# A change to a kernel

A Trainium2 kernel in raw Bass. Each change is traced through the code before it is run; then its result is given, and at the end why.

## The inputs

From the reference program:

~~~python
kernel_name = 'mk_adj_resnorm_d2_adj_r2_90fb25'
~~~

The reference program's inputs, by name, type and shape:

~~~text
x: float32 [64, 128, 128]
adj: float32 [128, 128]
L0_gnn_Wg0: float32 [128, 128]
L0_gnn_bg0: float32 [128]
L0_gnn_Wg1: float32 [128, 128]
L0_gnn_bg1: float32 [128]
L0_gnn_Wih: float32 [4, 512, 128]
L0_gnn_Whh: float32 [4, 512, 128]
L0_gnn_bih: float32 [4, 512]
L0_gnn_bhh: float32 [4, 512]
L1_gnn_W: float32 [128, 384]
~~~

## The kernel

This version passes the check below. Parts that the changes do not touch are left out, as marked.

~~~python
from contextlib import ExitStack
import concourse.bass as bass
from concourse import mybir
ALU = mybir.AluOpType
ACT = mybir.ActivationFunctionType
AX_X = mybir.AxisListType.X
F32 = mybir.dt.float32
F32R = mybir.dt.float32r
BF16 = mybir.dt.bfloat16
BATCH, STEPS, DIM = 64, 128, 128
P = 128
GB = 4
GROUPS = BATCH // GB
HEADS = 4
HEAD_DIM = DIM // HEADS
MAX_SKIP = 4
# ... lines 17 to 21 left out
WINDOWS = {p: STEPS // p for p in range(2, MAX_SKIP + 1)}
# ... lines 23 to 25 left out
def gates_of(step):
    return (GATE_I, GATE_G, GATE_O) if step == 0 else (GATE_F, GATE_I, GATE_G, GATE_O)
class Job:
    def __init__(self, p, pair, step, side, number, gates, later, turn, gates_of_last, distance, unsplit, unsplit_then, final):
        self.p, self.pair, self.step, self.side = p, pair, step, side
# ... lines 31 to 34 left out
        self.before = number - (distance - 1 + unsplit_then)
LAST_PAIR = {p: PAIRS[p] - 1 for p in PAIRS}
START = {2: (2, 6, 0)}
for _p in range(3, MAX_SKIP + 1):
# ... lines 39 to 44 left out
def body_jobs(p, pair):
    last = isinstance(pair, int) and pair == LAST_PAIR[p]
    final = last and p == MAX_SKIP
    after = (p + 1, 0) if last else (p, pair + 1)
    order = [(p, pair, step, side) for step in range(1, p - 1) for side in range(2)]
    order.append((p, pair, p - 1, 0))
    if not final:
        order.append((*after, 0, 0))
    order.append((p, pair, p - 1, 1))
    if not final:
        order.append((*after, 0, 1))
    place = {(0, 0): -3, (0, 1): -1}
    if p == 2 and isinstance(pair, int) and pair == 0:
# ... lines 58 to 62 left out
    for n, (p_, pair_, step, side) in enumerate(order):
        distance = n - place[step - 1, side] if step > 0 else 1
        jobs.append(Job(p_, pair_, step, side, pair * (2 * p) + (jobs0 + n), pair * (8 * (p - 1) + 6) + (gates0 + gates),
                        pair * (2 * (p - 1)) + (later0 + later), n % 2, gates_of_last, distance,
                        unsplit, unsplit_at.get((step - 1, side), 0), final))
        if step > 0:
            place[step, side], unsplit_at[step, side] = n, unsplit
            later += 1
        if p_ == MAX_SKIP and step == p_ - 1:
            unsplit += 1
        gates_of_last = len(gates_of(step))
        gates += gates_of_last
    return jobs
def reach(engine, semaphore, count):
    if not isinstance(count, int) or count > 0:
        engine.wait_ge(semaphore, count)
def build(nc, x, adj, Wg0, bg0, Wg1, bg1, Wih, Whh, bih, bhh, Wqkv, out):
    x_groups = x.rearrange("(g b) t d -> g t b d", b=GB)
    out_groups = out.rearrange("(g b) t d -> g t b d", b=GB)
    with ExitStack() as ctx:
        def sem(name):
            return ctx.enter_context(nc.semaphore(name))
        def sb(stack, name, shape, dtype=F32):
            return stack.enter_context(nc.sbuf_tensor(name, shape, dtype))
        bank = ctx.enter_context(nc.psum_tensor("bank", [P, 8, 512], F32))
        ident = sb(ctx, "ident", [P, P])
        ident_bf = sb(ctx, "ident_bf", [P, P], BF16)
        mask = sb(ctx, "mask", [P, 1, P], BF16)
# ... lines 91 to 110 stand in the diff
        rstd1 = [sb(ctx, f"rstd1{q}", [P, GB]) for q in range(2)]
# ... lines 112 to 121 stand in the diff
        adj_nat = sb(gcn_mem, "adj_nat", [P, P])
        adjT = sb(gcn_mem, "adjT", [P, P])
        wg0 = sb(gcn_mem, "wg0", [P, DIM])
        wg1 = sb(gcn_mem, "wg1", [P, DIM])
        bg0_rows = sb(gcn_mem, "bg0_rows", [P, DIM])
        bg1_rows = sb(gcn_mem, "bg1_rows", [P, DIM])
        bias0 = sb(gcn_mem, "bias0", [P, 1, DIM])
        bias1 = sb(gcn_mem, "bias1", [P, 1, P])
        raw = state[:].rearrange("k t b -> k (t b)")[:, 0:2 * MAX_SKIP * 4 * P].rearrange(
            "k (w p q r) -> k w p q r", w=2, p=MAX_SKIP, q=4)
        wih_raw, whh_raw = raw[:, 0], raw[:, 1]
        b_raw = sb(gcn_mem, "b_raw", [4 * MAX_SKIP, 2, P])
        b_sum = sb(gcn_mem, "b_sum", [4 * MAX_SKIP, P])
        ax = [sb(gcn_mem, f"ax{q}", [P, GB * STEPS]) for q in range(2)]
        pre0 = [sb(gcn_mem, f"pre0{q}", [P, GB, DIM]) for q in range(2)]
        h0 = [sb(gcn_mem, f"h0{q}", [P, GB, DIM]) for q in range(2)]
        ah = [sb(gcn_mem, f"ah{q}", [P, GB * STEPS]) for q in range(2)]
        pre1 = [sb(gcn_mem, f"pre1{q}", [P, GB * STEPS]) for q in range(2)]
        h1_hi = [sb(gcn_mem, f"h1_hi{q}", [P, GB * STEPS], F32R) for q in range(2)]
        h1_lo = [sb(gcn_mem, f"h1_lo{q}", [P, GB * STEPS], F32R) for q in range(2)]
        gcn_mem.close()
        step_mem = ExitStack()
# ... lines 144 to 146 left out
        cell = [sb(step_mem, f"cell{q}", [P, N]) for q in range(2)]
        cell_tanh = [sb(step_mem, f"cell_tanh{q}", [P, N]) for q in range(2)]
        hid = [sb(step_mem, f"hid{q}", [P, N]) for q in range(2)]
        hid_hi = [sb(step_mem, f"hid_hi{q}", [P, N], F32R) for q in range(2)]
        hid_lo = [sb(step_mem, f"hid_lo{q}", [P, N], F32R) for q in range(2)]
        step_mem.close()
        lstm_mem.close()
        attn_mem = ExitStack()
# ... lines 155 to 162 stand in the diff
        oT = [sb(attn_mem, f"oT{q}", [P, GB * STEPS]) for q in range(2)]
        z = [sb(attn_mem, f"z{q}", [P, GB, DIM]) for q in range(2)]
        res = [sb(attn_mem, f"res{q}", [P, GB, DIM]) for q in range(2)]
        neg_max = [sb(attn_mem, f"neg_max{q}", [P, HEADS]) for q in range(2)]
        den = [sb(attn_mem, f"den{q}", [P, GB * HEADS]) for q in range(2)]
        rden = [sb(attn_mem, f"rden{q}", [P, GB * HEADS, 1]) for q in range(2)]
        stats2 = [sb(attn_mem, f"stats2{q}", [P, GB, 6]) for q in range(2)]
        mv2 = [sb(attn_mem, f"mv2{q}", [P, GB, 2]) for q in range(2)]
        var2 = [sb(attn_mem, f"var2{q}", [P, GB]) for q in range(2)]
        rstd2 = [sb(attn_mem, f"rstd2{q}", [P, GB]) for q in range(2)]
        half_made, var1_done, var2_done = sem("half_made"), sem("var1_done"), sem("var2_done")
        adj_in, gcn_weights_in, lstm_weights_in = sem("adj_in"), sem("gcn_weights_in"), sem("lstm_weights_in")
        qkv_weights_in = sem("qkv_weights_in")
        x_in = [sem(f"x_in{q}") for q in range(2)]
        zeroed, ident_made, ident_bf_made = sem("zeroed"), sem("ident_made"), sem("ident_bf_made")
        prep_pe, adjT_done, prep_dve = sem("prep_pe"), sem("adjT_done"), sem("prep_dve")
        mask_made = sem("mask_made")
        ax_mm, ax_copied, xw_mm, pre0_done, h0_done = (sem(s) for s in ("ax_mm", "ax_copied", "xw_mm", "pre0_done", "h0_done"))
        ah_mm, ah_copied, hw_mm, pre1_done, hi1_done, lo1_done = (
            sem(s) for s in ("ah_mm", "ah_copied", "hw_mm", "pre1_done", "hi1_done", "lo1_done"))
        wT_mm, w_hi_done, w_lo_done = sem("wT_mm"), sem("w_hi_done"), sem("w_lo_done")
        bias_sum, bias_mm, bias_done = sem("bias_sum"), sem("bias_mm"), sem("bias_done")
        gate1_mm, gate1_done, cell1_done, tanh1_done, hid1_done, hid1_hi_done, pass1_done = (
            sem(s) for s in ("gate1_mm", "gate1_done", "cell1_done", "tanh1_done", "hid1_done", "hid1_hi_done", "pass1_done"))
        gate_mm, gate_done = sem("gate_mm"), sem("gate_done")
        in_cell_done, kept_done = sem("in_cell_done"), sem("kept_done")
        cell_done, tanh_done, hid_done, hid_hi_done, job_done = (
# ... lines 190 to 197 stand in the diff
            sem(s) for s in ("oT_done", "o_mm", "rden_done", "scaled_done", "z_done", "bn2_done", "mv2_done", "rstd2_done", "res_done"))
        stored = [sem(f"stored{q}") for q in range(2)]
        s_mm, max_done, exp_done, pT_mm, pT_done, pv_mm = (
            sem(s) for s in ("s_mm", "max_done", "exp_done", "pT_mm", "pT_done", "pv_mm"))
        QUADS = 2 * MAX_SKIP - 1
        quads = [(wih_raw, wih_hi, wih_lo, p) for p in range(MAX_SKIP)] + \
                [(whh_raw, whh_hi, whh_lo, p) for p in range(MAX_SKIP - 1)]
        def columns(buffer, p):
            return buffer[:, 0:WINDOWS[p] * CHUNK[p]].rearrange("k (w b) -> k w b", b=CHUNK[p])
        def window(buffer, j):
            n, p = CHUNK[j.p], j.p
            part = buffer[:, 0:WINDOWS[p] * p, :].rearrange("k (w s) b -> k w s b", s=p)
            return part[:, :, j.step, bass.ds(j.pair * (2 * n) + j.side * n, n)]
        HG_BANK, Q_BANK, K_BANK, O_BANK = 0, 1, 2, 3
        S_BANK, PT_BANK = (4, 5), (6, 7)
        AX_BANK, XW_BANK, AH_BANK, HW_BANK, GATE1_BANK, W_BANK = 0, 1, 2, 3, (4, 5, 6), (7, 4, 5, 6)
        def graph_schedule(engine, body):
            for g in range(4):
                body(g, g % 2)
            with engine.Fori(0, (GROUPS - 4) // 2) as i:
                for side in range(2):
                    body(i * 2 + (4 + side), side)
            for g in range(GROUPS, GROUPS + 4):
                body(g, g % 2)
# ... lines 222 to 228 stand in the diff
            for p in range(2, MAX_SKIP + 1):
                start = 1 if p == 2 else 0
                if start:
                    for j in body_jobs(p, 0):
                        job(j)
                if LAST_PAIR[p] - start > 1:
                    with engine.Fori(start, LAST_PAIR[p]) as pair:
                        for j in body_jobs(p, pair):
# ... lines 237 to 240 left out
                if p == MAX_SKIP:
                    between(-1)
                for n, j in enumerate(body_jobs(p, LAST_PAIR[p])):
                    job(j)
                    if p == MAX_SKIP:
                        between(n)
        def attention_schedule(engine, body, first):
            for g in range(first, 4):
                body(g, g % 2)
            with engine.Fori(0, (GROUPS - 6) // 2) as i:
                for side in range(2):
                    body(i * 2 + (4 + side), side)
            for g in range(GROUPS - 2, GROUPS + 2):
                body(g, g % 2)
        def exists(g):
            return not isinstance(g, int) or 0 <= g < GROUPS
        block = ctx.enter_context(nc.Block())
        @block.sync
        def _(sp):
            sp.dma_start(adj_nat[:], adj).then_inc(adj_in, 16)
            def load_x(g, q):
                reach(sp, ax_mm, g - 1)
                sp.dma_start(xr[q][:], x_groups[g]).then_inc(x_in[q], 16)
            load_x(0, 0)
            sp.dma_start(bg0_rows[:], bg0.partition_broadcast(P)).then_inc(gcn_weights_in, 16)
            sp.dma_start(bg1_rows[:], bg1.partition_broadcast(P)).then_inc(gcn_weights_in, 16)
            load_x(1, 1)
            with sp.Fori(0, GROUPS // 2 - 1) as i:
                for q in range(2):
                    load_x(i * 2 + (2 + q), q)
            def piece_loads(g, q):
                if exists(g + 2):
                    if isinstance(g, int) and g < 0:
                        sp.wait_ge(ax_mm, GROUPS)
                    reach(sp, y_done, g + 1)
                    sp.dma_start(xr[q][:], x_groups[g + 2]).then_inc(x_in[q], 16)
            def piece_keys(g, q):
                if exists(g + 1):
# ... lines 279 to 289 stand in the diff
                    sp.dma_start(out_groups[g - 2], res[q][:]).then_inc(stored[q], 16)
            def body(g, q):
                piece_loads(g, q)
                piece_keys(g, q)
                piece_store(g, q)
            attention_schedule(sp, body, -2)
            for q in range(2):
                sp.wait_ge(stored[q], 16 * GROUPS // 2)
        @block.gpsimd
        def _(pool):
            pool.memset(ident[:], 0.0).then_inc(zeroed, 1)
# ... lines 301 to 311 stand in the diff
                c = columns(cell[j.side], j.p)
                pool.wait_ge(gate_done, j.gates + 1)
                pool.tensor_tensor(c, columns(gate[j.turn][GATE_F], j.p), c, ALU.mult).then_inc(kept_done, 1)
            def gather_state(g, q):
                if not exists(g):
                    return
                reach(pool, hgT_mm, g - 1)
# ... lines 319 to 333 left out
            def between(n):
                if n == -1:
                    pool.wait_ge(hid_done, START[MAX_SKIP][0] + 2 * (MAX_SKIP - 2) + 1)
# ... lines 337 to 352 left out
        def _(pe):
# ... lines 354 to 361 left out
            def product(out_bank, hi, lo, x_hi, x_lo, first, last):
                pe.matmul(out_bank, lo, x_hi, start=first, stop=False)
                pe.matmul(out_bank, hi, x_lo, start=False, stop=False)
                return pe.matmul(out_bank, hi, x_hi, start=False, stop=last)
            def adj_x(g, q):
# ... lines 367 to 369 left out
                reach(pe, ax_copied, g)
                for b in range(GB):
                    mm = pe.matmul(bank[:, AX_BANK, b * P:(b + 1) * P], xr[q][:, b, :], adjT[:], start=True, stop=True)
                mm.then_inc(ax_mm, 1)
            def adj_h(g, q):
# ... lines 375 to 377 left out
                reach(pe, ah_copied, g)
                for b in range(GB):
                    mm = pe.matmul(bank[:, AH_BANK, b * P:(b + 1) * P], h0[q][:, b, :], adjT[:], start=True, stop=True)
                mm.then_inc(ah_mm, 1)
            def times_wg0(g, q):
# ... lines 383 to 385 left out
                reach(pe, pre0_done, g)
                for b in range(GB):
                    mm = pe.matmul(bank[:, XW_BANK, b * P:(b + 1) * P], ax[q][:, b * P:(b + 1) * P], wg0[:], start=True, stop=True)
                mm.then_inc(xw_mm, 1)
            def times_wg1(g, q):
# ... lines 391 to 393 left out
                reach(pe, pre1_done, g)
                pe.matmul(bank[:, HW_BANK, :], wg1[:], ah[q][:], start=True, stop=True).then_inc(hw_mm, 1)
            def pass1_gates(g, q):
                if not exists(g):
                    return
                if isinstance(g, int) and g == 0:
                    pe.wait_ge(w_lo_done, QUADS)
                    pe.wait_ge(bias_done, 1)
# ... lines 402 to 408 stand in the diff
                    raw, p = quads[n][0], quads[n][3]
                    if n == 0:
                        pe.wait_ge(lstm_weights_in, 16 * 4)
                        pe.wait_ge(bias_sum, 1)
                        pe.transpose(bank[:, W_BANK[0], 0:4 * MAX_SKIP], b_sum[:],
                                     ident[0:4 * MAX_SKIP, 0:4 * MAX_SKIP]).then_inc(bias_mm, 1)
                        pe.wait_ge(bias_done, 1)
                    reach(pe, w_lo_done, n - 3)
                    for k in QUARTERS:
                        mm = pe.transpose(bank[:, W_BANK[n % 4], k * P:(k + 1) * P], raw[:, p, k, :], ident[:])
                    mm.then_inc(wT_mm, 1)
# ... lines 420 to 428 left out
            def job(j):
                p = j.p
                whole = isinstance(j.number, int)
                if whole and j.number == 0:
                    pe.wait_ge(pass1_done, 4)
                    pe.wait_ge(pre1_done, GROUPS)
                if whole and j.number == 1:
                    pe.wait_ge(gate1_done, 3 * GROUPS)
                if whole and j.number == 3:
                    pe.wait_ge(pass1_done, GROUPS)
                if j.final and j.step == 1 and j.side == 0:
                    pe.wait_ge(gate_done, j.gates)
                if not (whole and j.number < 2) and not j.final:
                    pe.wait_ge(gate_done, j.gates - j.gates_of_last)
                x_hi, x_lo = (window(s, j) for s in (state_hi, state_lo))
                gates = gates_of(j.step)
                outs = {k: columns(bank[:, (4 if j.final else j.turn * 4) + k, :], p) for k in gates}
# ... lines 446 to 459 stand in the diff
                    return
                pe.wait_ge(hg_done, g + 1)
                reach(pe, x1T_done, g)
                for b in range(GB):
                    mm = pe.transpose(bank[:, HG_BANK, b * P:(b + 1) * P], hg[q][:, b, :], ident[:])
                mm.then_inc(hgT_mm, 1)
            def piece_x1T(g, q):
# ... lines 467 to 469 left out
                for b in range(GB):
                    mm = pe.transpose(bank[:, HG_BANK, b * P:(b + 1) * P], x1[q][:, b, :], ident[:])
                mm.then_inc(x1T_mm, 1)
            def piece_qk(g, q):
                if not exists(g):
                    return
                if isinstance(g, int) and g == 0:
                    pe.wait_ge(qkv_weights_in, 16)
                pe.wait_ge(x1T_done, g + 1)
                reach(pe, scaled_done, g - 2)
                pe.matmul(bank[:, K_BANK, :], wqkv[:, DIM:2 * DIM], x1T[q][:], start=True, stop=True).then_inc(k_mm, 1)
                reach(pe, v_done, g)
                pe.matmul(bank[:, Q_BANK, :], wqkv[:, 0:DIM], x1T[q][:], start=True, stop=True).then_inc(q_mm, 1)
# ... lines 483 to 489 stand in the diff
                mm.then_inc(v_mm, 1)
            def piece_o(g, q):
# ... lines 492 to 498 stand in the diff
            def scores(g, q, b):
                if not exists(g):
                    return
                n = g * GB + b
                if b == 0:
                    pe.wait_ge(k_in[q], g * 32 + (64 - 32 * q))
                reach(pe, exp_done, n - 1)
                if isinstance(g, int) and g == 0 and b == 0:
                    pe.wait_ge(gate_done, ALL_GATES)
# ... lines 508 to 515 stand in the diff
                n = g * GB + b
                pe.wait_ge(exp_done, n + 1)
                reach(pe, pT_done, n - 1)
                for h in range(HEADS):
                    mm = pe.transpose(bank[:, PT_BANK[b % 2], h * P:(h + 1) * P], probs[b % 2][:, h, :], ident[:])
                mm.then_inc(pT_mm, 1)
            def values(g, q, b):
                if not exists(g):
# ... lines 524 to 526 left out
                if b == 0:
                    pe.wait_ge(v_done, g + 1)
                    reach(pe, oT_done, g)
                for h in range(HEADS):
                    rows = slice(h * HEAD_DIM, (h + 1) * HEAD_DIM)
                    mm = pe.matmul(bank[rows, O_BANK, b * P:(b + 1) * P], v[q][:, b, rows], probsT[b % 2][:, h, :],
                                   start=True, stop=True)
                mm.then_inc(pv_mm, 1)
            def between(n):
# ... lines 536 to 539 left out
                if n == 3:
                    piece_hgT(1, 1)
                    piece_qk(0, 0)
                if n == 4:
                    piece_v(0, 0)
            lstm_schedule(pe, job, between)
            def body(g, q):
                r = (q + 1) % 2
                scores(g, q, 0)
                piece_x1T(g + 1, r)
# ... lines 550 to 558 stand in the diff
                piece_v(g + 1, r)
                values(g - 1, r, 3)
                scores(g, q, 3)
                turn_probs(g, 1)
                piece_o(g - 1, r)
                values(g, q, 0)
            attention_schedule(pe, body, 0)
        @block.scalar
        def _(act):
# ... lines 568 to 573 left out
            act.dma_start(whh_raw[:, 0:MAX_SKIP - 1], Whh[1:MAX_SKIP].rearrange("p (q r) k -> r p q k", r=P)).then_inc(
# ... lines 575 to 577 left out
            act.copy(ident_bf[:], ident[:]).then_inc(ident_bf_made, 1)
            def copy_ax(g, q):
# ... lines 580 to 582 left out
                reach(act, xw_mm, g - 1)
                act.copy(ax[q][:], bank[:, AX_BANK, :]).then_inc(ax_copied, 1)
            def relu0(g, q):
# ... lines 586 to 588 left out
                reach(act, ah_mm, g - 1)
                act.activation(h0[q][:], pre0[q][:], ACT.Relu).then_inc(h0_done, 1)
            def copy_ah(g, q):
# ... lines 592 to 594 left out
                reach(act, hw_mm, g - 1)
                act.copy(ah[q][:], bank[:, AH_BANK, :]).then_inc(ah_copied, 1)
            def relu1(g, q):
# ... lines 598 to 600 left out
                reach(act, gate1_mm, (g - 1) * 3)
                act.activation(h1_hi[q][:], pre1[q][:], ACT.Relu).then_inc(hi1_done, 1)
            def pass1_gates(g, q):
                if not exists(g):
                    return
                for n, k in enumerate(gates_of(0)):
                    act.wait_ge(gate1_mm, g * 3 + (n + 1))
                    act.activation(gate1[q][n][:], bank[:, GATE1_BANK[n], :], GATE_FUNCTION[k],
                                   bias=gate_bias[:, k:k + 1]).then_inc(gate1_done, 1)
            def pass1_tanh(g, q):
                if not exists(g):
                    return
                act.wait_ge(cell1_done, g + 1)
                act.activation(cell1_tanh[q][:], cell1[q][:], ACT.Tanh).then_inc(tanh1_done, 1)
            def split_weights(g):
                for n in weight_quads(g):
                    hi, p = quads[n][1], quads[n][3]
                    if n == 0:
                        act.wait_ge(bias_mm, 1)
# ... lines 620 to 626 stand in the diff
                copy_ax(g, q)
                split_weights(g)
                pass1_gates(g - 3, r)
                copy_ah(g - 1, r)
                pass1_tanh(g - 3, r)
                relu0(g, q)
            graph_schedule(act, graph_body)
            def job(j):
                p = j.p
                if not (isinstance(j.number, int) and j.number < 2):
                    act.wait_ge(hid_done, j.number - 1)
                for n, k in enumerate(gates_of(j.step)):
                    act.wait_ge(gate_mm, j.gates + (n + 1))
                    act.activation(columns(gate[j.turn][k], p), columns(bank[:, (4 if j.final else j.turn * 4) + k, :], p), GATE_FUNCTION[k],
                                   bias=gate_bias[:, 4 * (p - 1) + k:4 * (p - 1) + k + 1]).then_inc(gate_done, 1)
                act.wait_ge(cell_done, j.number + 1)
                act.activation(columns(cell_tanh[j.turn], p), columns(cell[j.side], p), ACT.Tanh).then_inc(tanh_done, 1)
            def copy_x1T(g, q):
                if not exists(g):
                    return
# ... lines 647 to 664 stand in the diff
                n = g * GB + b
                act.wait_ge(max_done, n + 1)
                reach(act, pT_mm, n - 1)
                if b == 0:
                    reach(act, rden_done, g - 1)
                for h in range(HEADS):
                    e = act.activation(probs[b % 2][:, h, :], bank[:, S_BANK[b % 2], h * P:(h + 1) * P], ACT.Exp,
                                       bias=neg_max[b % 2][:, h:h + 1], accum_out=den[q][:, b * HEADS + h:b * HEADS + h + 1])
                e.then_inc(exp_done, 1)
            def copy_pT(g, b):
                if not exists(g):
                    return
                n = g * GB + b
                act.wait_ge(pT_mm, n + 1)
                reach(act, pv_mm, n - 1)
                act.copy(probsT[b % 2][:], bank[:, PT_BANK[b % 2], :].rearrange("j (h i) -> j h i", h=HEADS)).then_inc(pT_done, 1)
            def between(n):
# ... lines 682 to 702 stand in the diff
        def _(dve):
            dve.wait_ge(adj_in, 16)
            dve.tensor_scalar(mask[:, 0, :], adj_nat[:], 0.0, MASKED, ALU.is_equal, ALU.mult).then_inc(mask_made, 1)
            dve.wait_ge(prep_pe, 1)
            dve.tensor_copy(adjT[:], bank[:, 0, 0:P]).then_inc(adjT_done, 1)
            dve.wait_ge(prep_pe, 3)
            dve.tensor_copy(bias0[:, 0, :], bank[:, 1, 0:P]).then_inc(prep_dve, 1)
            dve.tensor_copy(bias1[:, 0, :], bank[:, 3, 0:P]).then_inc(prep_dve, 1)
# ... lines 711 to 713 left out
            def add0(g, q):
# ... lines 715 to 717 left out
                reach(dve, h0_done, g - 1)
                dve.tensor_tensor(pre0[q][:], bank[:, XW_BANK, :].rearrange("t (b d) -> t b d", b=GB),
                                  bias0[:].to_broadcast([P, GB, DIM]), ALU.add).then_inc(pre0_done, 1)
            def add1(g, q):
# ... lines 722 to 724 left out
                reach(dve, lo1_done, g - 1)
                dve.tensor_tensor(pre1[q][:].rearrange("k (b t) -> k b t", b=GB),
                                  bank[:, HW_BANK, :].rearrange("k (b t) -> k b t", b=GB),
                                  bias1[:].to_broadcast([P, GB, STEPS]), ALU.add).then_inc(pre1_done, 1)
            def low1(g, q):
# ... lines 730 to 732 left out
                dve.scalar_tensor_tensor(out=h1_lo[q][:], in0=pre1[q][:], scalar=0.0, in1=h1_hi[q][:].bitcast(F32),
                                         op0=ALU.max, op1=ALU.subtract).then_inc(lo1_done, 1)
            def pass1_cell(g, q):
# ... lines 736 to 738 left out
                dve.tensor_tensor(cell1[q][:], gate1[q][0][:], gate1[q][1][:], ALU.mult).then_inc(cell1_done, 1)
            def group_states(buffer, g):
                return buffer[:, :, bass.ds(g * GB, GB)].rearrange("k t b -> k b t")
            def pass1_hidden(g, q):
# ... lines 743 to 746 left out
                dve.tensor_tensor(group_states(state, g), gate1[q][2][:].rearrange("k (b t) -> k b t", b=GB),
                                  cell1_tanh[q][:].rearrange("k (b t) -> k b t", b=GB), ALU.mult).then_inc(hid1_done, 1)
# ... lines 749 to 752 left out
                dve.tensor_copy(group_states(state_hi, g), group_states(state, g)).then_inc(hid1_hi_done, 1)
            def pass1_lo(g, q):
                if not exists(g):
                    return
                dve.wait_ge(hid1_hi_done, g + 1)
                dve.tensor_tensor(group_states(state_lo, g), group_states(state, g), group_states(state_hi, g).bitcast(F32),
                                  ALU.subtract).then_inc(pass1_done, 1)
            def split_weights(g):
# ... lines 761 to 768 stand in the diff
                pass1_hi(g - 4, q)
                low1(g - 2, q)
                pass1_lo(g - 4, q)
                split_weights(g)
                pass1_cell(g - 3, r)
                add0(g, q)
                pass1_hidden(g - 3, r)
            graph_schedule(dve, graph_body)
            def job(j):
# ... lines 778 to 780 left out
                if j.step == 0:
                    dve.wait_ge(gate_done, j.gates + 2)
                    dve.tensor_tensor(c, i_, g_, ALU.mult).then_inc(cell_done, 1)
                else:
                    new = columns(in_cell[j.turn], p)
                    dve.wait_ge(gate_done, j.gates + 3)
                    dve.tensor_tensor(new, i_, g_, ALU.mult).then_inc(in_cell_done, 1)
# ... lines 788 to 790 left out
                if j.step == p - 1:
                    full, hi, lo = (window(s, j) for s in (state, state_hi, state_lo))
                else:
                    full, hi, lo = (columns(s[j.side], p) for s in (hid, hid_hi, hid_lo))
                dve.wait_ge(tanh_done, j.number + 1)
                dve.tensor_tensor(full, o_, columns(cell_tanh[j.turn], p), ALU.mult).then_inc(hid_done, 1)
                if p == MAX_SKIP and j.step == p - 1:
                    return
                dve.wait_ge(hid_done, j.number + 1)
                dve.tensor_copy(hi, full).then_inc(hid_hi_done, 1)
                dve.wait_ge(hid_hi_done, j.split + 1)
                dve.tensor_tensor(lo, full, hi.bitcast(F32), ALU.subtract).then_inc(job_done, 1)
            def maximum(g, b):
# ... lines 804 to 806 left out
                dve.wait_ge(s_mm, n + 1)
                reach(dve, exp_done, n - 1)
                dve.tensor_reduce(neg_max[b % 2][:], bank[:, S_BANK[b % 2], :].rearrange("i (h j) -> i h j", h=HEADS),
# ... lines 810 to 823 left out
            def residual1(g, q):
# ... lines 825 to 827 left out
                dve.wait_ge(x_in[q], g * 8 + (16 - 8 * q) + 16 * (GROUPS // 2))
                reach(dve, x1_done, (g - 1) * GB)
# ... lines 830 to 832 left out
                partial_stats(y[q], stats1[q], bn1_done)
            def norm1(g, q):
                if not exists(g):
                    return
                dve.wait_ge(rstd1_done, g + 1)
                reach(dve, x1_kept, g - 1)
                reach(dve, x1T_mm, g - 1)
# ... lines 840 to 856 stand in the diff
                dve.wait_ge(exp_done, (g + 1) * GB)
                dve.reciprocal(rden[q][:, :, 0], den[q][:]).then_inc(rden_done, 1)
            def residual2(g, q):
                if not exists(g):
                    return
                dve.wait_ge(o_mm, g + 1)
                dve.wait_ge(rden_done, g + 1)
                dve.tensor_tensor(z[q][:].rearrange("t b (h d) -> t (b h) d", h=HEADS),
                                  bank[:, K_BANK, :].rearrange("t (c d) -> t c d", d=HEAD_DIM),
                                  rden[q][:].to_broadcast([P, GB * HEADS, HEAD_DIM]), ALU.mult).then_inc(scaled_done, 1)
                dve.wait_ge(scaled_done, g + 1)
# ... lines 868 to 871 left out
            def norm2(g, q):
# ... lines 873 to 875 left out
                reach(dve, stored[q], g * 8 - 8 * q)
                for b in range(GB):
                    last = dve.tensor_scalar(res[q][:, b, :], z[q][:, b, :], mv2[q][:, b, 0:1], rstd2[q][:, b:b + 1],
                                             ALU.subtract, ALU.mult)
                last.then_inc(res_done, 1)
            def between(n):
                if n == 0:
                    residual1(0, 0)
                    dve.wait_ge(bn1_done, 1)
                    mean_var(0, stats1[0], mv1[0], mv1_done)
                if n == 1:
                    norm1(0, 0)
                if n == 3:
# ... lines 889 to 896 stand in the diff
                r = (q + 1) % 2
                maximum(g, 0)
                reciprocal(g - 1, r)
                residual2(g - 2, q)
# ... lines 901 to 914 stand in the diff
           "L0_gnn_bih", "L0_gnn_bhh", "L1_gnn_W")
def kernel(**inputs):
    import numpy as np
    import concourse.bacc as bacc
    from concourse.bass_utils import run_bass_kernel_spmd
    nc = bacc.Bacc("TRN2", target_bir_lowering=False, num_devices=1)
    arrays, args = {}, []
    for name in _INPUTS:
        a = np.ascontiguousarray(inputs[name])
        arrays[f"in_{name}"] = a
        args.append(nc.dram_tensor(f"in_{name}", a.shape, mybir.dt.from_np(a.dtype), kind="ExternalInput").ap())
    args.append(nc.dram_tensor("out_dram", (BATCH, STEPS, DIM), F32, kind="ExternalOutput").ap())
# ... lines 927 to 929 left out
~~~

## The check

Each version is built for the chip and then run in the instruction-level simulator with its race detector on. The run must end, and the outputs must be finite and agree with the reference within bounds. A version can fail by a data race, a semaphore race, a deadlock, NaN or inf, wrong values, a read of memory that it has not written, or a refusal by the build. The simulator fills memory that was never written with NaN and refuses most reads of bytes that still belong to an earlier tile.

## Change 1, to the kernel above

~~~diff
--- before.py
+++ after.py
@@ -91,20 +91,28 @@
         wqkv = sb(ctx, "wqkv", [P, 3 * DIM])
         xr = [sb(ctx, f"xr{q}", [P, GB, DIM]) for q in range(2)]
         state = sb(ctx, "state", [P, STEPS, BATCH])
-        k_diag = [sb(ctx, f"k_diag{q}", [P, GB, HEADS, STEPS]) for q in range(2)]
         gate_bias = sb(ctx, "gate_bias", [P, 4 * MAX_SKIP])
-        pass1_mem = ExitStack()
-        gate1 = [[sb(pass1_mem, f"gate1{q}{k}", [P, GB * STEPS]) for k in range(3)] for q in range(2)]
-        cell1 = [sb(pass1_mem, f"cell1{q}", [P, GB * STEPS]) for q in range(2)]
-        cell1_tanh = [sb(pass1_mem, f"cell1_tanh{q}", [P, GB * STEPS]) for q in range(2)]
-        pass1_mem.close()
+        k_diag = [sb(ctx, "k_diag0", [P, 2 * GB, HEADS, STEPS], F32R)]
+        def weights(stack, name, p):
+            return sb(stack, f"{name}{p}", [P, 4, P], F32R)
+        early_mem = ExitStack()
+        wih_hi = [weights(early_mem, "wih_hi", p) for p in range(1, MAX_SKIP)]
+        wih_lo = [weights(early_mem, "wih_lo", p) for p in range(1, MAX_SKIP)]
+        whh_hi = [weights(early_mem, "whh_hi", p) for p in range(2, MAX_SKIP)]
+        whh_lo = [weights(early_mem, "whh_lo", p) for p in range(2, MAX_SKIP)]
+        cell1_tanh = [sb(early_mem, f"cell1_tanh{q}", [P, GB * STEPS]) for q in range(2)]
+        cell1 = [sb(early_mem, f"cell1{q}", [P, GB * STEPS]) for q in range(2)]
+        gate1 = [[sb(early_mem, f"gate1{q}{k}", [P, GB * STEPS]) for k in range(3)] for q in range(2)]
+        early_mem.close()
         hg = [sb(ctx, f"hg{q}", [P, GB, STEPS]) for q in range(2)]
         y = [sb(ctx, f"y{q}", [P, GB, DIM]) for q in range(2)]
         x1 = [sb(ctx, f"x1{q}", [P, GB, DIM]) for q in range(2)]
         x1T = [sb(ctx, "x1T0", [P, GB * STEPS])]
-        qT = [sb(ctx, "qT0", [P, GB * STEPS])]
-        kT = [sb(ctx, "kT0", [P, GB, STEPS])]
+        q_hi = [sb(ctx, "q_hi0", [P, GB * STEPS], F32R)]
+        q_lo = [sb(ctx, "q_lo0", [P, GB * STEPS], F32R)]
+        k_parts = [sb(ctx, "k_parts0", [P, 2 * GB, STEPS], F32R)]
         v = [sb(ctx, "v0", [P, GB, DIM])]
+        k_diag.append(sb(ctx, "k_diag1", [P, 2 * GB, HEADS, STEPS], F32R))
         stats1 = [sb(ctx, f"stats1{q}", [P, GB, 6]) for q in range(2)]
         mv1 = [sb(ctx, f"mv1{q}", [P, GB, 2]) for q in range(2)]
         var1 = [sb(ctx, f"var1{q}", [P, GB]) for q in range(2)]
@@ -112,10 +120,10 @@
         minus_half = sb(ctx, "minus_half", [P, GB])
         eps = sb(ctx, "eps", [P, GB])
         lstm_mem = ExitStack()
-        wih_hi = sb(lstm_mem, "wih_hi", [P, MAX_SKIP, 4, P], F32R)
-        wih_lo = sb(lstm_mem, "wih_lo", [P, MAX_SKIP, 4, P], F32R)
-        whh_hi = sb(lstm_mem, "whh_hi", [P, MAX_SKIP - 1, 4, P], F32R)
-        whh_lo = sb(lstm_mem, "whh_lo", [P, MAX_SKIP - 1, 4, P], F32R)
+        wih_hi.append(weights(lstm_mem, "wih_hi", MAX_SKIP))
+        wih_lo.append(weights(lstm_mem, "wih_lo", MAX_SKIP))
+        whh_hi.append(weights(lstm_mem, "whh_hi", MAX_SKIP))
+        whh_lo.append(weights(lstm_mem, "whh_lo", MAX_SKIP))
         state_hi = sb(lstm_mem, "state_hi", [P, STEPS, BATCH], F32R)
         state_lo = sb(lstm_mem, "state_lo", [P, STEPS, BATCH], F32R)
         gcn_mem = ExitStack()
@@ -155,8 +163,9 @@
         ctx.enter_context(attn_mem)
         x1_all = sb(attn_mem, "x1_all", [P, BATCH, DIM])
         x1T.append(sb(attn_mem, "x1T1", [P, GB * STEPS]))
-        qT.append(sb(attn_mem, "qT1", [P, GB * STEPS]))
-        kT.append(sb(attn_mem, "kT1", [P, GB, STEPS]))
+        q_hi.append(sb(attn_mem, "q_hi1", [P, GB * STEPS], F32R))
+        q_lo.append(sb(attn_mem, "q_lo1", [P, GB * STEPS], F32R))
+        k_parts.append(sb(attn_mem, "k_parts1", [P, 2 * GB, STEPS], F32R))
         v.append(sb(attn_mem, "v1", [P, GB, DIM]))
         probs = [sb(attn_mem, f"probs{q}", [P, HEADS, STEPS]) for q in range(2)]
         probsT = [sb(attn_mem, f"probsT{q}", [P, HEADS, STEPS]) for q in range(2)]
@@ -190,8 +199,9 @@
             sem(s) for s in ("cell_done", "tanh_done", "hid_done", "hid_hi_done", "job_done"))
         hg_done, hgT_mm, y_done, bn1_done, mv1_done, rstd1_done, x1_done, x1_kept = (
             sem(s) for s in ("hg_done", "hgT_mm", "y_done", "bn1_done", "mv1_done", "rstd1_done", "x1_done", "x1_kept"))
-        x1T_mm, x1T_done, q_mm, qT_done, k_mm, kT_done, v_mm, v_done = (
-            sem(s) for s in ("x1T_mm", "x1T_done", "q_mm", "qT_done", "k_mm", "kT_done", "v_mm", "v_done"))
+        x1T_mm, x1T_done, q_mm, q_hi_done, q_lo_done, k_mm, k_hi_done, k_lo_done, v_mm, v_done = (
+            sem(s) for s in ("x1T_mm", "x1T_done", "q_mm", "q_hi_done", "q_lo_done", "k_mm", "k_hi_done", "k_lo_done",
+                             "v_mm", "v_done"))
         k_zeroed = sem("k_zeroed")
         k_in = [sem(f"k_in{q}") for q in range(2)]
         oT_done, o_mm, rden_done, scaled_done, z_done, bn2_done, mv2_done, rstd2_done, res_done = (
@@ -222,7 +232,7 @@
         def weight_quads(g):
             if not isinstance(g, int) or g > 2:
                 return ()
-            return ((0, 1), (2, 3, 4), (5, 6))[g]
+            return ((), (0, 1, 2), (3, 4, 5, 6))[g]
         def lstm_schedule(engine, job, between):
             for j in first_jobs():
                 job(j)
@@ -279,11 +289,12 @@
                     r = (q + 1) % 2
                     if isinstance(g, int) and g < 1:
                         sp.wait_ge(k_zeroed, r + 1)
-                    sp.wait_ge(kT_done, g + 2)
+                    sp.wait_ge(k_lo_done, g + 2)
                     reach(sp, s_mm, (g - 1) * GB + GB)
                     for h in range(HEADS):
                         rows = slice(h * HEAD_DIM, (h + 1) * HEAD_DIM)
-                        sp.dma_start(k_diag[r][rows, :, h, :], kT[r][rows, :, :]).then_inc(k_in[r], 16)
+                        sp.dma_start(k_diag[r][rows, :, h, :].bitcast(F32),
+                                     k_parts[r][rows, :, :].bitcast(F32)).then_inc(k_in[r], 16)
             def piece_store(g, q):
                 if exists(g - 2):
                     sp.wait_ge(res_done, g - 1)
@@ -301,11 +312,12 @@
             pool.wait_ge(zeroed, 1)
             pool.affine_select(out=ident[:], in_=ident[:], compare_op=ALU.not_equal, fill=1.0, base=0,
                                pattern=[[-1, P]], channel_multiplier=1).then_inc(ident_made, 1)
-            for q in range(2):
-                pool.memset(k_diag[q][:], 0.0).then_inc(k_zeroed, 1)
+            pool.memset(k_diag[0][:].bitcast(F32), 0.0).then_inc(k_zeroed, 1)
             pool.memset(minus_half[:], -0.5).then_inc(half_made, 1)
             pool.memset(eps[:], EPS).then_inc(half_made, 1)
             pool.wait_ge(half_made, 2)
+            pool.wait_ge(pass1_done, GROUPS)
+            pool.memset(k_diag[1][:].bitcast(F32), 0.0).then_inc(k_zeroed, 1)
             def job(j):
                 if j.step == 0:
                     return
@@ -402,7 +414,7 @@
                 pe.wait_ge(lo1_done, g + 1)
                 reach(pe, gate1_done, g * 3)
                 for n, k in enumerate(gates_of(0)):
-                    product(bank[:, GATE1_BANK[n], :], wih_hi[:, 0, k, :], wih_lo[:, 0, k, :], h1_hi[q][:], h1_lo[q][:], True,
+                    product(bank[:, GATE1_BANK[n], :], wih_hi[0][:, k, :], wih_lo[0][:, k, :], h1_hi[q][:], h1_lo[q][:], True,
                             True).then_inc(gate1_mm, 1)
             def turn_weights(g):
                 for n in weight_quads(g):
@@ -446,14 +458,14 @@
                 for n, k in enumerate(gates):
                     if j.final and not (j.step == 1 and j.side == 0):
                         pe.wait_ge(gate_done, j.gates - j.gates_of_last + n + 1)
-                    mm = product(outs[k], wih_hi[:, p - 1, k, :], wih_lo[:, p - 1, k, :], x_hi, x_lo, True, j.step == 0)
+                    mm = product(outs[k], wih_hi[p - 1][:, k, :], wih_lo[p - 1][:, k, :], x_hi, x_lo, True, j.step == 0)
                     if j.step == 0:
                         mm.then_inc(gate_mm, 1)
                 if j.step > 0:
                     pe.wait_ge(job_done, j.before)
                     h_hi, h_lo = (columns(s[j.side], p) for s in (hid_hi, hid_lo))
                     for k in gates:
-                        product(outs[k], whh_hi[:, p - 2, k, :], whh_lo[:, p - 2, k, :], h_hi, h_lo, False,
+                        product(outs[k], whh_hi[p - 2][:, k, :], whh_lo[p - 2][:, k, :], h_hi, h_lo, False,
                                 True).then_inc(gate_mm, 1)
             def piece_hgT(g, q):
                 if not exists(g):
@@ -483,7 +495,7 @@
             def piece_v(g, q):
                 if not exists(g):
                     return
-                pe.wait_ge(qT_done, g + 1)
+                pe.wait_ge(q_lo_done, g + 1)
                 for b in range(GB):
                     mm = pe.matmul(bank[:, Q_BANK, b * P:(b + 1) * P], x1T[q][:, b * P:(b + 1) * P],
                                    wqkv[:, 2 * DIM:3 * DIM], start=True, stop=True)
@@ -492,7 +504,8 @@
                 if not exists(g):
                     return
                 pe.wait_ge(oT_done, g + 1)
-                reach(pe, kT_done, g + 3 if not isinstance(g, int) else min(g + 3, GROUPS))
+                reach(pe, scaled_done, g)
+                reach(pe, k_lo_done, g + 3 if not isinstance(g, int) else min(g + 3, GROUPS))
                 for b in range(GB):
                     mm = pe.transpose(bank[:, K_BANK, b * P:(b + 1) * P], oT[q][:, b * P:(b + 1) * P], ident[:])
                 mm.then_inc(o_mm, 1)
@@ -508,8 +521,10 @@
                     pe.wait_ge(mask_made, 1)
                     pe.wait_ge(ident_bf_made, 1)
                 out_bank = bank[:, S_BANK[b % 2], :].rearrange("i (h j) -> i h j", h=HEADS)
-                pe.matmul(out_bank, qT[q][:, b * P:(b + 1) * P], k_diag[q][:, b, :, :], start=True, stop=False)
-                pe.matmul(out_bank, ident_bf[:], mask[:].to_broadcast([P, HEADS, P]), start=False, stop=True).then_inc(s_mm, 1)
+                pe.matmul(out_bank, ident_bf[:], mask[:].to_broadcast([P, HEADS, P]), start=True, stop=False)
+                tokens = slice(b * P, (b + 1) * P)
+                product(out_bank, q_hi[q][:, tokens], q_lo[q][:, tokens], k_diag[q][:, b, :, :], k_diag[q][:, GB + b, :, :],
+                        False, True).then_inc(s_mm, 1)
             def turn_probs(g, b):
                 if not exists(g):
                     return
@@ -550,9 +565,9 @@
                 turn_probs(g - 1, 2)
                 values(g - 1, r, 1)
                 scores(g, q, 1)
+                piece_qk(g + 1, r)
                 turn_probs(g - 1, 3)
                 piece_hgT(g + 2, q)
-                piece_qk(g + 1, r)
                 values(g - 1, r, 2)
                 scores(g, q, 2)
                 turn_probs(g, 0)
@@ -620,7 +635,7 @@
                         act.copy(gate_bias[:], bank[:, W_BANK[0], 0:4 * MAX_SKIP]).then_inc(bias_done, 1)
                         act.wait_ge(bias_done, 1)
                     act.wait_ge(wT_mm, n + 1)
-                    act.copy(hi[:, p, :, :], bank[:, W_BANK[n % 4], :].rearrange("k (q r) -> k q r", q=4)).then_inc(w_hi_done, 1)
+                    act.copy(hi[p][:], bank[:, W_BANK[n % 4], :].rearrange("k (q r) -> k q r", q=4)).then_inc(w_hi_done, 1)
             def graph_body(g, q):
                 r = (q + 1) % 2
                 relu1(g - 2, q)
@@ -647,18 +662,29 @@
                 act.wait_ge(x1T_mm, g + 1)
                 reach(act, v_mm, g - 1)
                 act.copy(x1T[q][:], bank[:, HG_BANK, :]).then_inc(x1T_done, 1)
-            def copy_qT(g, q):
+            def high_k(g, q):
+                if not exists(g):
+                    return
+                act.wait_ge(k_mm, g + 1)
+                reach(act, k_in[q], g * 32 - 32 * q)
+                act.copy(k_parts[q][:, 0:GB, :], bank[:, K_BANK, :].rearrange("k (b t) -> k b t", b=GB)).then_inc(k_hi_done, 1)
+            def high_q(g, q):
                 if not exists(g):
                     return
                 act.wait_ge(q_mm, g + 1)
                 reach(act, s_mm, (g - 1) * GB)
-                act.mul(qT[q][:], bank[:, Q_BANK, :], HEAD_DIM ** -0.5).then_inc(qT_done, 1)
-            def copy_kT(g, q):
-                if not exists(g):
-                    return
-                act.wait_ge(k_mm, g + 1)
-                reach(act, k_in[q], g * 32 - 32 * q)
-                act.copy(kT[q][:], bank[:, K_BANK, :].rearrange("k (b t) -> k b t", b=GB)).then_inc(kT_done, 1)
+                act.mul(q_hi[q][:], bank[:, Q_BANK, :], HEAD_DIM ** -0.5).then_inc(q_hi_done, 1)
+            def copy_v(g, q):
+                if not exists(g):
+                    return
+                act.wait_ge(v_mm, g + 1)
+                reach(act, pv_mm, (g - 1) * GB)
+                act.copy(v[q][:], bank[:, Q_BANK, :].rearrange("t (b d) -> t b d", b=GB)).then_inc(v_done, 1)
+            def copy_oT(g, q):
+                if not exists(g):
+                    return
+                act.wait_ge(pv_mm, (g + 1) * GB)
+                act.copy(oT[q][:], bank[:, O_BANK, :]).then_inc(oT_done, 1)
             def exponentials(g, q, b):
                 if not exists(g):
                     return
@@ -682,21 +708,25 @@
                 if n == 2:
                     copy_x1T(0, 0)
                 if n == 3:
-                    copy_kT(0, 0)
-                    copy_qT(0, 0)
+                    high_k(0, 0)
+                    high_q(0, 0)
+                if n == 4:
+                    copy_v(0, 0)
             lstm_schedule(act, job, between)
             def body(g, q):
                 r = (q + 1) % 2
                 copy_x1T(g + 1, r)
                 exponentials(g, q, 0)
                 copy_pT(g - 1, 2)
+                high_k(g + 1, r)
                 exponentials(g, q, 1)
-                copy_kT(g + 1, r)
-                copy_qT(g + 1, r)
+                high_q(g + 1, r)
                 copy_pT(g - 1, 3)
                 exponentials(g, q, 2)
                 copy_pT(g, 0)
+                copy_oT(g - 1, r)
                 exponentials(g, q, 3)
+                copy_v(g + 1, r)
                 copy_pT(g, 1)
             attention_schedule(act, body, 0)
         @block.vector
@@ -761,8 +791,8 @@
                 for n in weight_quads(g):
                     _, hi, lo, p = quads[n]
                     dve.wait_ge(w_hi_done, n + 1)
-                    dve.tensor_tensor(lo[:, p, :, :], bank[:, W_BANK[n % 4], :].rearrange("k (q r) -> k q r", q=4),
-                                      hi[:, p, :, :].bitcast(F32), ALU.subtract).then_inc(w_lo_done, 1)
+                    dve.tensor_tensor(lo[p][:], bank[:, W_BANK[n % 4], :].rearrange("k (q r) -> k q r", q=4),
+                                      hi[p][:].bitcast(F32), ALU.subtract).then_inc(w_lo_done, 1)
             def graph_body(g, q):
                 r = (q + 1) % 2
                 add1(g - 2, q)
@@ -840,17 +870,18 @@
                 for b in range(GB):
                     dve.tensor_scalar(x1[q][:, b, :], y[q][:, b, :], mv1[q][:, b, 0:1], rstd1[q][:, b:b + 1],
                                       ALU.subtract, ALU.mult).then_inc(x1_done, 1)
-            def copy_v(g, q):
-                if not exists(g):
-                    return
-                dve.wait_ge(v_mm, g + 1)
-                reach(dve, pv_mm, (g - 1) * GB)
-                dve.tensor_copy(v[q][:], bank[:, Q_BANK, :].rearrange("t (b d) -> t b d", b=GB)).then_inc(v_done, 1)
-            def copy_oT(g, q):
-                if not exists(g):
-                    return
-                dve.wait_ge(pv_mm, (g + 1) * GB)
-                dve.tensor_copy(oT[q][:], bank[:, O_BANK, :]).then_inc(oT_done, 1)
+            def low_k(g, q):
+                if not exists(g):
+                    return
+                dve.wait_ge(k_hi_done, g + 1)
+                dve.tensor_tensor(k_parts[q][:, GB:2 * GB, :], bank[:, K_BANK, :].rearrange("k (b t) -> k b t", b=GB),
+                                  k_parts[q][:, 0:GB, :].bitcast(F32), ALU.subtract).then_inc(k_lo_done, 1)
+            def low_q(g, q):
+                if not exists(g):
+                    return
+                dve.wait_ge(q_hi_done, g + 1)
+                dve.scalar_tensor_tensor(out=q_lo[q][:], in0=bank[:, Q_BANK, :], scalar=HEAD_DIM ** -0.5,
+                                         in1=q_hi[q][:].bitcast(F32), op0=ALU.mult, op1=ALU.subtract).then_inc(q_lo_done, 1)
             def reciprocal(g, q):
                 if not exists(g):
                     return
@@ -889,8 +920,9 @@
                     residual1(1, 1)
                     dve.wait_ge(bn1_done, 2)
                     mean_var(1, stats1[1], mv1[1], mv1_done)
+                    low_k(0, 0)
+                    low_q(0, 0)
                 if n == 4:
-                    copy_v(0, 0)
                     norm1(1, 1)
             lstm_schedule(dve, job, between)
             def body(g, q):
@@ -901,14 +933,14 @@
                 stats_ready(g - 2, bn2_done)
                 maximum(g, 1)
                 mean_var(g - 2, stats2[q], mv2[q], mv2_done)
+                low_k(g + 1, r)
                 residual1(g + 2, q)
                 stats_ready(g + 2, bn1_done)
                 maximum(g, 2)
                 mean_var(g + 2, stats1[q], mv1[q], mv1_done)
+                low_q(g + 1, r)
                 norm2(g - 2, q)
-                copy_oT(g - 1, r)
                 maximum(g, 3)
-                copy_v(g + 1, r)
                 norm1(g + 2, q)
             attention_schedule(dve, body, 0)
 _INPUTS = ("x", "adj", "L0_gnn_Wg0", "L0_gnn_bg0", "L0_gnn_Wg1", "L0_gnn_bg1", "L0_gnn_Wih", "L0_gnn_Whh",
~~~

### Trace

1. The hunks in order.
- Allocation: `k_diag0` becomes `[P, 2*GB, HEADS, STEPS]` F32R, 16 KiB a partition. `early_mem` holds per-p weight tiles, `cell1_tanh`, `cell1` and `gate1`, then closes. `q_hi0`, `q_lo0`, `k_parts0` replace `qT0`, `kT0`; `k_diag1` follows `v0`.
- `lstm_mem` keeps only the p = 4 weights; `attn_mem` gains `q_hi1`, `q_lo1`, `k_parts1`.
- Semaphores `q_hi_done`, `q_lo_done`, `k_hi_done`, `k_lo_done` replace `qT_done`, `kT_done`.
- `weight_quads` moves to g = 1, 2.
- SP: the key DMA waits `k_lo_done` and reads `k_parts`.
- Pool: the `k_diag[1]` memset moves behind `pass1_done >= GROUPS`.
- PE: weight indexing; `piece_v` waits `q_lo_done`; `piece_o` gains `scaled_done`; `scores` puts the mask first, then a `product`; `piece_qk` moves up.
- ACT: `high_k`, `high_q`, and `copy_v`, `copy_oT` taken from DVE.
- DVE: `low_k`, `low_q` added.

2. Overlap layout, assuming freed space is reused from the same base in order. Each weight tile is 4·128·4 = 2 KiB. Offsets in KiB: `wih_hi` 0–6, `wih_lo` 6–12, `whh_hi` 12–16, `whh_lo` 16–20, `cell1_tanh` 20–24, `cell1` 24–28, `gate1` 28–40. Over it: `hg` 0–4, `y` 4–8, `x1` 8–12, `x1T0` 12–14, `q_hi0` 14–16, `q_lo0` 16–18, `k_parts0` 18–22, `v0` 22–24, `k_diag1` 24–40, stats above 40. So `k_diag1` covers exactly `cell1` and `gate1`.

3. Does the `k_diag[1]` memset collide with pass-1 readers? It waits `pass1_done >= 16`. `pass1_lo(15)` waits `hid1_hi_done >= 16`, raised by `pass1_hi`, after `pass1_hidden` read `gate1[q][2]` and `cell1_tanh`; the tanh waited `cell1_done`, which follows the reads of `gate1[q][0]`, `[1]`. The waits in `pass1_hidden` and `pass1_hi` are left out. The pool's first printed work afterwards waits `gate_done` of a step-1 job, and SP waits `k_zeroed >= 2` at g = 0 before writing `k_diag[1]`. `pass1_done` does not depend on the pool, so no cycle forms.

4. Do `hg`, `y`, `x1` overwrite live weights? Offsets 0–20 hold weights for p ≤ 3 only; p = 4 jobs read `wih_hi[3]`, `whh_hi[2]` in `lstm_mem`. The first writer is the pool after `pool.wait_ge(hid_done, START[MAX_SKIP][0] + 2 * (MAX_SKIP - 2) + 1)`, a p = 4 job number. That `hid_done` follows `tanh_done`, `gate_done` and `gate_mm` of a p = 4 job, and the Trainium skill, TensorE page, states that matmuls complete in program order, so all p = 3 weight reads are over. `y`, `x1`, `x1T0`, `q`, `k_parts0`, `v0` all descend from `hg_done` through `hgT_mm`, `x1T_mm`, `k_mm`, `q_mm`, `v_mm`.

5. Space. `k_diag` grows by 8 KiB for `k_diag0`; the region over `early_mem` grows from 20 (old 4+4+4+2+2+2+2) to 40, while old `k_diag1` (8) goes and `lstm_mem` weights fall from 28 to 8 KiB. LSTM phase: +8 −8 +20 −20 = 0. Attention phase: fixed part +20, `attn_mem` +4. Old fixed part: ident 0.5, 0.25, 0.25, wqkv 1.5, xr 4, state 32, k_diag 16, region 20, about 75. New about 95; `attn_mem`: x1_all 32, x1T1 2, q 4, k_parts1 4, v1 2, probs 8, oT, z, res 12, about 65. About 160 KiB, well under 208.

6. Moved weight quads: who writes `W_BANK = (7, 4, 5, 6)`, shared with `GATE1_BANK`? n = 4, 5, 6 wait `w_lo_done >= 1, 2, 3`; n = 3 needs 0. ACT `split_weights(2)` waits `wT_mm` for n = 3..6; PE n = 6 needs the low part of n = 2, done in DVE body 1. DVE body 1: `split_weights(1)` needs ACT body 1, where only `copy_ax(1)` stands before it. `pass1_gates(0)` runs at body 3 and waits `w_lo_done >= QUADS` = 7 before touching banks 4–6. The PE graph body is left out; its order with `turn_weights` is not traced. Each bank is read by ACT, then by DVE after `w_hi_done`, never together.

7. K_BANK turns. Users: K matmul in `piece_qk(g+1)`, `high_k`, `low_k`, `piece_o(g-1)`, `residual2`. In PE body g, `piece_qk(g+1)` waits `scaled_done >= g-1`, that is `residual2(g-2)`, which reads the output of `piece_o(g-2)` from PE body g−1: ordered. `piece_o(g-1)` waits `k_lo_done >= g+2`, that is `low_k(g+1)`, which waited `k_hi_done`. At the end no `piece_qk` exists: `piece_o(15)` waits `scaled_done >= 15`, `residual2(14)` in DVE body 16. At g = 0, `piece_qk(1)` has no reach; it follows `scores(0)`, which waited `k_in[0] >= 64`, whose DMAs waited `k_lo_done >= 1`. Closed.

8. Q_BANK. `piece_qk(g)` waits `v_done >= g`; `high_q` waits `q_mm`; `low_q` waits `q_hi_done`; `piece_v` waits `q_lo_done >= g+1`; `copy_v` waits `v_mm`. One engine at a time. `scores(g)` reads `q_hi`, `q_lo` after `piece_v(g)` on PE, which waited `q_lo_done`. Rewrites: `high_q(g)` waits `s_mm >= 4(g-1)`, all of group g−2, and `low_q` inherits that.

9. `k_parts[q]`: `high_k(g)` waits `k_in[q] >= 32g − 32q`; g = 2, q = 0 gives 64, g = 3, q = 1 gives 64, the four DMAs of group g−2. `low_k` writes the other half after `k_hi_done`. The DMA carries 8 slots, both halves, F32 on both sides, so no cast.

10. `copy_oT(g)` on ACT writes `oT[q]`, last read by `piece_o(g-2)`. It waits `pv_mm >= 4(g+1)`, raised by `values(g,3)` in PE body g+1, after `piece_o(g-2)` in body g−1. O_BANK is rewritten by `values(g+1,0)` after `oT_done >= g+1`. Ordered.

11. Cycles in a middle body g. ACT `high_k(g+1)` needs `piece_qk(g+1)`, which needs `copy_x1T(g+1)`, `residual2(g-2)` and `copy_v(g)`, all earlier; PE before it needs `copy_pT(g-1,1)`, `exp_done` from the previous body and `turn_probs(g-1,2)`. DVE `maximum(g,1)` needs `scores(g,1)`, before `piece_qk`. `low_k` then `residual1(g+2)` needs `piece_hgT(g+2)`, after `turn_probs(g-1,3)`, met. `low_q` needs `high_q`, after `exponentials(g,1)`. ACT `copy_oT(g-1)` needs `values(g-1,3)`, behind `piece_v(g+1)`, which needs `low_q(g+1)`, behind `maximum(g,2)` and `scores(g,2)`; ACT has done `copy_pT(g,0)` needs only `turn_probs(g,0)`. `exponentials(g,3)` needs `scores(g,3)`, before `piece_o`. `turn_probs(g,1)` precedes `piece_o`. `mean_var` and pool lines are left out. In `between(3)`, `low_k(0)` follows PE `piece_qk(0)` and ACT `high_k(0)` at the same n. No cycle appears.

12. Scores accumulation. The mask matmul starts the group with `start=True` over all 512 columns and 128 partitions; three F32R matmuls add lo·hi, hi·lo, hi·hi. By the Trainium skill, PSUM page, the bits are set everywhere, so they accumulate. `q_lo` is scale·Q − `q_hi`, scaled alike. DVE ops take one PSUM input each. The moving operand `k_diag[q][:, b, :, :]` is 512 contiguous columns. Off-diagonal blocks are zeroed over the whole tile before the DMAs. Whether the build accepts F32R operands written through an F32 view, the Trainium skill does not say.

13. Weighing. No printed line yields a race, cycle or overflow. The riskiest new access is the write of `hg` and `k_diag1` over `early_mem`, closed by the `hid_done` wait of `between(-1)` and `pool.wait_ge(pass1_done, GROUPS)`. The F32R views remain open. The forecast is a pass.

Verdict before the run: it passes the check (chance of passing: 66 in 100).

### Result

The version passed the check.

## Why change 1 passed

A near version failed with a data race:

~~~text
PsumBankConflict: PSUM bank conflict (core 0): PE WRITE(bank) and the earlier DVE READ(bank) both use PSUM bank 2, partitions 0-31, and nothing orders them: the earlier instruction is DVE instruction #893 and engine PE is only synchronized with DVE instructions through #891.
Prior Instruction I-4863 : DVE TensorTensor wait:S[rden_done]>=15 out=[dt.float32@z0_set:[[512, 128], [1, 512]]] in=[dt.float32@bank_set+1024:[[4096, 128], [1, 512]], dt.float32@rden0_set:[[16, 128], [1, 16], [0, 32]]] op=AluOpType.mult  update:S[scaled_done]++1
[cut]
~~~

From that version to this one:

~~~diff
--- before.py
+++ after.py
@@ -505,4 +505,5 @@
                     return
                 pe.wait_ge(oT_done, g + 1)
+                reach(pe, scaled_done, g)
                 reach(pe, k_lo_done, g + 3 if not isinstance(g, int) else min(g + 3, GROUPS))
                 for b in range(GB):
~~~

The weakest place is `K_BANK` (bank 2) at the tail. `piece_o(g)` transposes into it while `residual2(g-1)` on DVE may still be reading it.

Before the change, `copy_oT(g)` ran on DVE after `residual2(g-1)`, so `pe.wait_ge(oT_done, g + 1)` implied that read was over. With `copy_oT` on ACT, that wait reaches DVE through pieces of later groups, such as `exponentials(g+1, q, 2)` and its `max_done` wait, and for g = 15 those pieces do not exist.

In middle trips `k_lo_done >= g + 3` still covers it, since `low_k(g+2)` follows `residual2(g-1)` on DVE. At the end the count is capped at 16, which `low_k(15)` meets in DVE body 14, while `residual2(14)` runs in body 16. `piece_o(14)` is still covered, through `scores(15, q, 3)`, `exp_done` and `maximum(15, 1)`. For `piece_o(15)`, the printed line that orders it is `reach(pe, scaled_done, g)`.

The near version lacks that line. Its message names the DVE TensorTensor with `rden_done>=15`, output `z0` and update `scaled_done`, which is `residual2(14)`. The PE instruction is cut from the message. `residual2(14)` waits `o_mm >= 15`, so `piece_qk(15)` and `piece_o(14)` come before it, and the only later write to bank 2 in the printed PE body is `piece_o(15)`.

The deciding rule is the message's: a PE write and a DVE read of one bank must be ordered. The Trainium skill, PSUM page, agrees: two engines in one bank and quadrant at once raise `PSUM_COLLISION` and corrupt reads. A chip run of either version: not run.

The trace in hindsight. Step 7 decided it: `piece_o(15)` waits `scaled_done >= 15`, which is `residual2(14)`, the read in the near version's message. It did not say that moving `copy_oT` off DVE made this wait necessary, and it skipped `piece_o(14)`. Step 13 ranked `early_mem` as riskiest; the one failure shown is in `K_BANK`.

Step 11 is false in "needs only `turn_probs(g,0)`": `copy_pT(g,0)` also waits `pv_mm >= 4g − 1`, from `values(g-1,2)`, earlier on PE, so no cycle forms. Step 3 is false in "`pass1_done` does not depend on the pool": the weight transposes that pass 1 waits for read `ident`, which the pool makes, but it does so before `pool.wait_ge(pass1_done, GROUPS)`, so that wait closes no cycle either.

Step 2 assumed the allocator's layout, and step 4 depends on it; steps 3, 6 and 11 rested on left-out lines. The pass shows no fault from those, or from the F32R views of step 12, for the build and simulator only; it does not print the layout.

To carry over. When an instruction moves to another engine, list each wait on its semaphore and check what that wait implied about earlier work on the old engine's queue. Test this on the last trips, where counts are capped and later pieces do not exist.
